# A change to a kernel

A Trainium2 kernel in Tile. Each change is traced through the code before it is run; then its result is given, and at the end why.

## The inputs

The reference program's inputs, by name, type and shape:

~~~text
x: float32 [128, 128, 128, 1]
L0_tok_w1: float32 [8, 8, 1, 64]
L0_tok_g1: float32 [64]
L0_tok_b1: float32 [64]
L0_tok_m1: float32 [64]
L0_tok_v1: float32 [64]
L0_tok_w2: float32 [4, 4, 64, 256]
L0_tok_g2: float32 [256]
L0_tok_b2: float32 [256]
L0_tok_m2: float32 [256]
L0_tok_v2: float32 [256]
L0_attn_Wq: float32 [256, 256]
L0_attn_Wk: float32 [256, 256]
L0_attn_Wv: float32 [256, 256]
L0_attn_w_mlp: float32 [32]
L0_attn_b_mlp: float32 [1]
L0_ffn_norm_w: float32 [256]
L0_ffn_router_w: float32 [4, 256]
L0_ffn_router_b: float32 [4]
L0_ffn_qkv_w: float32 [4, 192, 64]
L0_ffn_proj_w: float32 [4, 64, 64]
L0_ffn_proj_b: float32 [4, 64]
L0_ffn_out_w: float32 [256, 256]
L1_attn_Wq: float32 [256, 256]
L1_attn_bq: float32 [256]
L1_attn_Wk: float32 [256, 256]
L1_attn_bk: float32 [256]
L1_attn_Wv: float32 [256, 256]
L1_attn_bv: float32 [256]
L1_ffn_gate_w: float32 [256, 8]
L1_ffn_gate_b: float32 [8]
L1_ffn_w1: float32 [8, 256, 1024]
L1_ffn_b1: float32 [8, 1024]
L1_ffn_w2: float32 [8, 1024, 256]
L1_ffn_b2: float32 [8, 256]
~~~

## The kernel

This version passes the check below. Parts that the changes do not touch are left out, as marked.

~~~python
from contextlib import ExitStack
import numpy as np
import concourse.bass as bass
import concourse.tile as tile
from concourse import mybir
from concourse.bass_types import dram_disjoint_views
from concourse.masks import make_identity
from concourse._compat import with_exitstack
F32 = mybir.dt.float32
I32 = mybir.dt.int32
AF = mybir.ActivationFunctionType
ALU = mybir.AluOpType
AX = mybir.AxisListType
PSUM = bass.MemoryType.PSUM
DRAM = bass.MemoryType.DRAM
P = 128
B = 128
T = 64
D = 256
# ... lines 20 to 32 stand in the diff
        nc.vector.memset(self.nhalf, -0.5)
    def buffers(self, big):
        self.x0 = big.tile([P, B * T], F32, name="x0")
        self.x1 = big.tile([P, B * T], F32, name="x1")
    def halves(self, order):
        return [x.rearrange("p (t b) -> p t b", b=B) for x in (self.x0, self.x1)]
def bcast(ap, axis, n):
    v = ap.unsqueeze(axis)
    shape = list(v.shape)
    shape[axis] = n
    return v.to_broadcast(shape)
def ln_stats(c, pool, src, n, tag):
    nc = c.nc
    mv = pool.tile([P, n, 2], F32, tag=f"mv{tag}", name=f"mv{tag}")
    rs = pool.tile([P, n], F32, tag=f"rs{tag}", name=f"rs{tag}")
    st = pool.tile([P, n, 6], F32, tag=f"st{tag}", name=f"st{tag}")
    for i in range(n):
        nc.vector.bn_stats(st[:, i, :], src[:, i, :])
    for i in range(n):
        nc.vector.bn_aggr(mv[:, i, :], st[:, i, :])
    nc.vector.tensor_scalar_add(rs, mv[:, :, 1], LN_EPS)
    nc.gpsimd.tensor_tensor(rs, rs, c.nhalf[:, :n], ALU.pow)
    return mv, rs
def ln_chunk(c, pool, src, n, dst, tag):
    mv, rs = ln_stats(c, pool, src, n, tag)
    for i in range(n):
        c.nc.vector.tensor_scalar(
            dst[:, i, :], src[:, i, :], mv[:, i, 0:1], rs[:, i : i + 1], ALU.subtract, ALU.mult
        )
def transpose_chunk(c, psum, xn, t0, n, order):
    nc = c.nc
    dst = c.halves(order)
    for fc in range(2):
        for i0 in range(0, n, 4):
            pt = psum.tile([P, 4, B], F32, tag="pt", name="pt")
            for i in range(4):
                nc.tensor.transpose(pt[:, i, :], xn[:, i0 + i, fc * P : (fc + 1) * P], c.ident)
            nc.scalar.copy(dst[fc][:, t0 + i0 : t0 + i0 + 4, :], pt)
def tokenizer(c, x, w1, bn1, w2, bn2):
    tc, nc, h2 = c.tc, c.nc, c.h2
    with (
        tc.tile_pool(name="tw", bufs=1) as wp,
        tc.tile_pool(name="tx", bufs=3) as xp,
        tc.tile_pool(name="ta", bufs=6) as ap_,
        tc.tile_pool(name="tp1", bufs=3, space=PSUM) as ps1,
        tc.tile_pool(name="tp2", bufs=4, space=PSUM) as ps2,
    ):
# ... lines 80 to 83 left out
        for k in range(2):
            nc.scalar.dma_start(w1bd[k * 64 : (k + 1) * 64, k * 64 : (k + 1) * 64], w1)
            nc.scalar.dma_start(bnv1[k * 64 : (k + 1) * 64, :], bn1)
        w2s = wp.tile([P, 8, D], F32, name="w2s")
        for k in (0, 4):
            nc.scalar.dma_start(w2s[:, k : k + 4, :], w2[k : k + 4].rearrange("k p c -> p k c"))
        for k in range(2):
            nc.scalar.dma_start(bnv2[k * 64 : (k + 1) * 64], bn2)
        def scale_offset(bnv, shape, name):
            s = wp.tile(shape, F32, name=f"s{name}")
            o = wp.tile(shape, F32, name=f"o{name}")
            nc.vector.tensor_scalar_add(s, bnv(3), BN_EPS)
            nc.gpsimd.tensor_tensor(s, s, c.nhalf[:, 0 : shape[1]], ALU.pow)
# ... lines 97 to 103 left out
        def conv1(ph):
            xt = xp.tile([P, 8, B], F32, tag="xt", name="xt")
            nc.sync.dma_start(xt, x[ph])
            a = ap_.tile([P, 8, B], F32, tag="a", name="a")
            d = ap_.tile([P, 8, B], F32, tag="d", name="d")
            for hf in range(2):
                pa = ps1.tile([P, 4, B], F32, tag="pa", name="pa")
                nc.tensor.matmul(pa, w1bd, xt[:, hf * 4 : hf * 4 + 4, :], start=True, stop=True)
                nc.scalar.activation(
                    a[:, hf * 4 : hf * 4 + 4, :], pa, AF.Identity, bias=o1, scale=s1
# ... lines 114 to 118 left out
            inner[ph], outer[ph] = a, d
        def conv2(oh):
            rows = [(kh, 2 * oh - 1 + kh) for kh in range(4) if 0 <= 2 * oh - 1 + kh < 16]
            taps = [(k * 4 + kh, src[ph]) for kh, ph in rows for k, src in ((0, inner), (1, outer))]
            for ab in range(4):
                pc = ps2.tile([P, 8, B // 2], F32, tag="pc", name="pc")
                for n, (k, src) in enumerate(taps):
                    for par in range(2):
                        r = slice(par * 64, par * 64 + 64)
                        nc.tensor.matmul(
                            pc[r],
                            w2s[:, k, ab * 64 : ab * 64 + 64],
# ... lines 131 to 134 left out
                f = ab // 2 * 128 + oh * 16 + ab % 2 * 8
                o, i = h2[:, :, f : f + 8], pc.rearrange("p w n -> p n w")
                if ab % 2:
                    nc.vector.tensor_scalar(
                        o, i, s2[:, ab : ab + 1], o2[:, ab : ab + 1], ALU.mult, ALU.add
                    )
                else:
                    nc.scalar.activation(
                        o, i, AF.Identity, bias=o2[:, ab : ab + 1], scale=s2[:, ab : ab + 1]
                    )
        for ph in range(16):
            conv1(ph)
            if ph >= 2 and ph % 2 == 0:
                conv2(ph // 2 - 1)
        conv2(7)
def relu_attention(c, wqkv, wmlp, bmlp):
    tc, nc, h2 = c.tc, c.nc, c.h2
    NB = 16
    NP = NB // 2
    with (
        tc.tile_pool(name="aw", bufs=1) as wp,
        tc.tile_pool(name="an", bufs=2) as np_,
        tc.tile_pool(name="ab", bufs=2) as bp,
        tc.tile_pool(name="aat", bufs=1) as atp,
        tc.tile_pool(name="amv", bufs=3) as mvp,
        tc.tile_pool(name="amg", bufs=5) as mgp,
        tc.tile_pool(name="ae", bufs=3) as ep,
        tc.tile_pool(name="aps", bufs=2, space=PSUM) as pss,
        tc.tile_pool(name="apc", bufs=2, space=PSUM) as psc,
        tc.tile_pool(name="apq", bufs=3, space=PSUM) as psq,
        tc.tile_pool(name="apt", bufs=1, space=PSUM) as pst,
    ):
# ... lines 167 to 185 left out
        class Block:
            def __init__(self, b0):
                self.b0, self.p0 = b0, b0 // 2
                self.pc, self.q, self.ps = {}, {}, {}
            def statistics(self, half):
                if half == 0:
                    self.st = np_.tile([P, NP, 6], F32, tag="st", name="st")
# ... lines 193 to 196 left out
            def factors(self):
                self.rs = rs = np_.tile([P, NP], F32, tag="rs", name="rs")
# ... lines 199 to 204 left out
            def normal(self, n):
                if n == 0:
                    self.xn = np_.tile([P, NP, D], F32, tag="xn", name="xn", bufs=1)
                i = slice(n, n + 1)
                nc.scalar.activation(
                    self.xn[:, n], h2[:, self.p0 + n], AF.Identity, bias=self.nb[:, i], scale=self.rs[:, i]
                )
            def transpose(self, i):
                if i == 0:
                    self.xT = bp.tile([P, 2, NP, P], F32, tag="xT", name="xT")
                self.ps["x", i] = pt = psq.tile([P, 2, 2, P], F32, tag="pq", name="pt")
                for fc in range(2):
                    for n in range(2):
                        nc.tensor.transpose(
                            pt[:, fc, n], self.xn[:, 2 * i + n, fc * P : fc * P + P], c.ident
                        )
# ... lines 221 to 280 left out
            def outcome(self, hf):
                self.ps["o", hf] = po = [psq.tile([P, NP, T], F32, tag="pq", name="po") for _ in range(2)]
                for n in range(NP):
                    for g in range(4):
                        for par in range(2):
                            r = slice(par * 64, par * 64 + 64)
                            f = (hf * 4 + g) * 32
                            nc.tensor.matmul(
                                po[par][g * 32 : g * 32 + 32, n],
                                self.v[r, n, f : f + 32],
                                self.at[r, n % 2 * 32 + n // 2 * 8 + hf * 4 + g, :],
                                start=True,
                                stop=True,
                            )
# ... lines 295 to 298 left out
            def back(self, hf, i):
                self.ps["h", hf, i] = pt = psq.tile([P, 4, P], F32, tag="pq", name="pto")
# ... lines 301 to 304 left out
            def added(self, hf, i):
                p0 = self.p0 + 4 * i
                hv = h2[:, p0 : p0 + 4].rearrange("p n (d g) -> p n g d", g=8)[:, :, hf * 4 : hf * 4 + 4]
                pt = self.ps.pop(("h", hf, i))
                nc.vector.tensor_add(hv, hv, pt.rearrange("p n (g d) -> p n g d", d=32))
        class Chunk:
            def __init__(self, blk, q0):
                self.blk, self.q0, self.parts, self.m = blk, q0, {}, {}
                self.pc = blk.pc.pop(q0)
                self.pq = self.pc[:, : 2 * NB * 8].rearrange("p (c i t) -> p c i t", c=2, i=NB)
                self.q = blk.q.pop(q0)
# ... lines 316 to 332 left out
            def add(self, i0, hf, last=False):
# ... lines 334 to 351 left out
            def transpose(self):
                self.pt = pt = pst.tile([P, 8, 64], F32, tag="pt", name="pt")
                rows = c.ident.rearrange("p (a b r) -> p b a r", b=2, r=32)
                for j in range(8):
                    for par in range(2):
                        nc.tensor.matmul(
                            pt[par * 64 : par * 64 + 64, j], self.e[:, j], rows[:, par], start=True, stop=True
                        )
            def transposed(self):
                blk, q0 = self.blk, self.q0
                if q0 == 0:
                    blk.at = atp.tile([P, 64, T], F32, tag="at", name="at")
                nc.scalar.copy(blk.at[:, :, q0 : q0 + 8], self.pt.rearrange("p q c -> p c q"))
        blocks = [Block(b0) for b0 in range(0, B, NB)]
# ... lines 366 to 489 left out
def expert_attention(c, hd, normw, wr, br, wqkv, wvT, wproj, bproj, wout):
    tc, nc, h2 = c.tc, c.nc, c.h2
    SCALE = float(1.0 / np.sqrt(np.float32(32)))
    NP = B // 2
    NB = 4
    with (
        tc.tile_pool(name="fw", bufs=1) as wp,
        tc.tile_pool(name="fb", bufs=3) as bp,
        tc.tile_pool(name="fn", bufs=2) as np_,
        tc.tile_pool(name="fv", bufs=3) as vp,
        tc.tile_pool(name="fe", bufs=4) as ep,
        tc.tile_pool(name="fps", bufs=2, space=PSUM) as pss,
        tc.tile_pool(name="fpq", bufs=4, space=PSUM) as psq,
    ):
# ... lines 504 to 522 left out
        one = wp.tile([P, NB], F32, name="one")
# ... lines 524 to 538 left out
        pb = psq.tile([4, D], F32, tag="pq", name="pb")
        for fc in range(2):
# ... lines 541 to 550 left out
        class Block:
            def __init__(self, p0):
                self.p0, self.gT = p0, gTs[p0 // NB % 3]
            def statistics(self, n0):
                if n0 == 0:
                    self.mv = np_.tile([P, NB, 2], F32, tag="mv", name="mv")
                    self.st = np_.tile([P, NB, 6], F32, tag="st", name="st")
# ... lines 558 to 560 left out
            def factors(self):
                self.rs = rs = np_.tile([P, NB], F32, tag="rs", name="rs")
# ... lines 563 to 575 left out
            def normal(self, n):
                if n == 0:
                    self.xn = np_.tile([P, NB, D], F32, tag="xn", name="xn")
                hn, i, g = h2[:, self.p0 + n, :], slice(n, n + 1), nc.gpsimd
                g.tensor_scalar(
                    self.xn[:, n, :], hn, self.mv[:, n, 0:1], self.ra[:, i], ALU.subtract, ALU.mult
                )
                g.tensor_scalar(hn, hn, self.rs[:, i], self.mr[:, i], ALU.mult, ALU.subtract)
            def transpose(self, fc):
                self.pt = psq.tile([P, NB, P], F32, tag="pq", name="ptx")
                for n in range(NB):
                    nc.tensor.transpose(self.pt[:, n], self.xn[:, n, fc * P : fc * P + P], c.ident)
# ... lines 588 to 616 left out
        class Pair:
            def __init__(self, p, blk):
                self.p, self.n, self.blk = p, p % NB, blk
                self.xT = blk.xT[:, :, p % NB, :]
                self.e, self.sm, self.pT = {}, {}, {}
                self.qk = vp.tile([P, 4, 2, 2, P], F32, tag="qk", name="qk", bufs=2)
                self.v = vp.tile([P, 4, 2, D], F32, tag="v", name="v")
# ... lines 624 to 672 left out
            def exponents(self, x):
                nc.scalar.activation(self.e[x], self.e[x], AF.Exp, scale=SCALE)
            def sums(self, x):
                nc.vector.tensor_reduce(self.sm[x], self.e[x], AX.X, ALU.add)
                nc.vector.reciprocal(self.sm[x], self.sm[x])
            def weights(self, x):
                e, sm = self.e[x], self.sm[x]
                s2 = sm.rearrange("p (m e) -> p m e", e=2)
                nc.gpsimd.tensor_mul(s2, s2, bcast(self.blk.gate[:, self.n, x::2], 1, 8))
                nc.gpsimd.tensor_mul(e, e, bcast(sm, 2, T))
            def transposed(self, x):
                e = self.e.pop(x)
                self.pT[x] = pT = ep.tile([P, 2, 4, P], F32, tag="pT", name="pT")
                for h in range(2):
                    pt = psq.tile([P, 4, P], F32, tag="pq", name="pt")
                    for cq in range(4):
                        i = h * 8 + cq * 2
                        nc.tensor.transpose(
                            pt[:, cq, :], e[:, i : i + 2, :].rearrange("p e s -> p (e s)"), c.ident
                        )
                    nc.scalar.copy(pT[:, h], pt)
            def mixed(self):
                pz = psq.tile([P, 2, P], F32, tag="pq", name="pz")
                for fc in range(2):
                    for j in range(2):
                        t = slice(j * 64, j * 64 + 64)
# ... lines 699 to 709 left out
            def output(self):
                p = self.p
                po = psq.tile([P, D], F32, tag="pq", name="po")
                for fc in range(2):
                    nc.tensor.matmul(po, self.z[:, fc], wo[:, fc, :], start=(fc == 0), stop=False)
                nc.tensor.matmul(po, self.blk.gT, bn[:, self.n, :], start=False, stop=True)
                nc.vector.tensor_add(h2[:, p], h2[:, p], po)
                if p % 4 == 3:
                    nc.sync.dma_start(
                        hd[2 * p - 6 : 2 * p + 2].rearrange("(n b) t f -> (b t) n f", b=2),
                        h2[:, p - 3 : p + 1],
                    )
        blocks = [Block(p0) for p0 in range(0, NP, NB)]
        work = {}
        def at(n, place, f, *a):
            key = (n, place) if n >= 0 else "first"
            work.setdefault(key, []).append(lambda: f(*a))
        for b, x in enumerate(blocks):
# ... lines 728 to 731 left out
            for k in range(NB):
                at(n - 8 + k, "POOL", x.normal, k)
# ... lines 734 to 744 left out
        def do(key):
            for step in work.pop(key, ()):
                step()
        do("first")
        with tc.manual_schedule():
            old, cur = None, Pair(0, blocks[0])
            for fc in range(2):
                cur.queries_keys(fc)
                cur.values(fc)
            for p in range(NP):
                new = Pair(p + 1, blocks[(p + 1) // NB]) if p + 1 < NP else None
# ... lines 756 to 758 left out
                cur.scores()
                cur.less_max(0)
                cur.less_max(1)
# ... lines 762 to 765 left out
                cur.exponents(0)
                if new:
                    new.queries_keys(1)
                cur.exponents(1)
                cur.sums(0)
                cur.weights(0)
                do((p, "DVE"))
                do((p, "ACT2"))
                cur.sums(1)
                cur.weights(1)
                do((p, "DVE2"))
                do((p, "POOL"))
                if old:
                    old.mixed()
                if new:
                    new.values(0)
                    new.values(1)
                if old:
                    old.output()
                do((p, "PE"))
                old, cur = cur, new
            for x in range(2):
                old.transposed(x)
            old.mixed()
            do((NP, "ACT"))
            old.output()
        assert not work
def linear_attention(c, hd, wqkv, bqkv):
    tc, nc, h = c.tc, c.nc, c.h
    with (
        tc.tile_pool(name="ln", bufs=2) as np_,
# ... lines 797 to 805 stand in the diff
        tc.tile_pool(name="lw", bufs=1) as wp,
        tc.tile_pool(name="ls", bufs=1) as sp,
        tc.tile_pool(name="lpq", bufs=2, space=PSUM) as psq,
        tc.tile_pool(name="lpv", bufs=2, space=PSUM) as psv,
        tc.tile_pool(name="lps", bufs=1, space=PSUM) as pss,
        tc.tile_pool(name="lpo", bufs=2, space=PSUM) as pso,
    ):
        w = wp.tile([P, 2, 3 * D], F32, name="w")
        nc.sync.dma_start(w, wqkv.rearrange("(c p) n -> p c n", p=P))
        bs = wp.tile([P, 3 * D], F32, name="bs")
        nc.scalar.dma_start(bs, bqkv.partition_broadcast(P))
        ones = wp.tile([P, P], F32, name="ones")
        nc.gpsimd.memset(ones, 1.0)
        am = wp.tile([P, P], F32, name="am")
        nc.gpsimd.memset(am, 0.0)
        for hp in range(4):
            q = wp.tile([P, 16, D], F32, tag="q", name="q")
            k = wp.tile([P, 16, D], F32, tag="k", name="k")
            v = wp.tile([P, 16, D], F32, tag="v", name="v")
            for i in range(0, 16, 2):
                pv = psv.tile([P, 2, D], F32, tag="pv", name="pv")
                for j in range(2):
                    t = hp * 16 + i + j
# ... lines 829 to 843 left out
                nc.vector.tensor_add(v[:, i : i + 2, :], pv, bcast(bs[:, 2 * D : 3 * D], 1, 2))
            q3 = q.rearrange("p t (g d) -> p (t g) d", d=32)
            st = sp.tile([P, P], F32, tag="st", name="st")
            mc = sp.tile([P, 1], F32, tag="mc", name="mc")
            dg = sp.tile([P, P], F32, tag="dg", name="dg")
            nc.vector.tensor_reduce(st, q3, AX.X, ALU.max)
            pm = pss.tile([P, P], F32, tag="pm", name="pm")
            nc.tensor.transpose(pm, st, c.ident)
            nc.vector.tensor_reduce(mc, pm, AX.X, ALU.max)
            nc.vector.tensor_scalar_mul(dg, c.ident, mc)
            pb = pss.tile([P, P], F32, tag="pm", name="pb")
            nc.tensor.matmul(pb, ones, dg, start=True, stop=True)
            nc.vector.tensor_sub(q3, q3, bcast(pb, 2, 32))
            nc.scalar.activation(q3, q3, AF.Exp)
            nc.vector.tensor_reduce(st, q3, AX.X, ALU.add)
            pr = pss.tile([P, P], F32, tag="pm", name="pr")
            nc.tensor.matmul(pr, ones, st, start=True, stop=True)
# ... lines 861 to 866 left out
            for hh in range(2):
                nc.vector.tensor_reduce(ks[:, hh], kr[:, hh], AX.X, ALU.max)
            for hh in range(2):
                nc.vector.tensor_sub(k4[:, hh], k4[:, hh], bcast(ks[:, hh], 1, T))
            nc.scalar.activation(k, k, AF.Exp)
            for hh in range(2):
                nc.vector.tensor_reduce(ks[:, hh], kr[:, hh], AX.X, ALU.add)
            nc.vector.reciprocal(ks, ks)
            for hh in range(2):
                nc.gpsimd.tensor_mul(k4[:, hh], k4[:, hh], bcast(ks[:, hh], 1, T))
            k3 = k.rearrange("p t (g d) -> p (t g) d", d=32)
            v3 = v.rearrange("p t (g d) -> p (t g) d", d=32)
            pa = pss.tile([P, P], F32, tag="pa", name="pa")
            for d in range(32):
                nc.tensor.matmul(pa, k3[:, :, d], q3[:, :, d], start=(d == 0), stop=(d == 31))
            for hh in range(2):
                r = slice(hh * 64, hh * 64 + 64)
                nc.vector.tensor_mul(am[r, r], pa[r, r], rq[r, r])
            vT = sp.tile([P, 32, B], F32, tag="vT", name="vT")
            for d0 in range(0, 32, 4):
                pt = psq.tile([P, 4, B], F32, tag="pq", name="pt")
                for d in range(4):
                    nc.tensor.transpose(pt[:, d, :], v3[:, :, d0 + d], c.ident)
                nc.scalar.copy(vT[:, d0 : d0 + 4, :], pt)
            for d0 in range(0, 32, 4):
                po = pso.tile([P, 4, 2, T], F32, tag="po", name="po")
                for d in range(4):
# ... lines 894 to 917 stand in the diff
            tc.tile_pool(name="mnp", bufs=3, space=PSUM) as npp,
            tc.tile_pool(name="mgp", bufs=1, space=PSUM) as gpp,
# ... lines 920 to 927 stand in the diff
                        for fc in range(2):
                            nc.tensor.transpose(
                                pt[:, j, fc, :], xc[:, i + j, fc * P : fc * P + P], c.ident
                            )
                    xt = np_.tile([P, 2, 2, B], F32, tag="xt", name="xt")
                    nc.scalar.copy(xt, pt)
                    for j in range(2):
                        for fc in range(2):
                            nc.tensor.matmul(
                                pl[:, t0 + i + j, :],
                                xt[:, j, fc, :],
                                wgs[:, fc, :],
                                start=(fc == 0),
                                stop=(fc == 1),
                            )
            def g8(name):
# ... lines 944 to 951 stand in the diff
            nc.scalar.activation(pb, pb, AF.Exp)
            nc.vector.tensor_reduce(m, pb, AX.X, ALU.add)
# ... lines 954 to 967 stand in the diff
                nc.vector.tensor_tensor_scan(cs[:, :, e], one, oh[:, :, e], 0.0, ALU.mult, ALU.add)
            before = gp.tile([P, P], F32, name="before")
            nc.gpsimd.memset(before, 1.0)
# ... lines 971 to 1119 stand in the diff
    o["x"] = x.transpose(2, 5, 3, 6, 4, 1, 0).reshape(16, P, 8, B)
    o["w1"] = i["L0_tok_w1"].reshape(64, 64)
    o["bn1"] = np.stack([i[f"L0_tok_{k}1"] for k in "gbmv"], axis=1)
    w2 = i["L0_tok_w2"].reshape(4, 4, 64, 8, 2, 8, 2).transpose(0, 1, 2, 4, 6, 3, 5).reshape(4, 4, 64, D)
    o["w2"] = np.concatenate([w2[:, 1:3], w2[:, 0::3]], axis=0).reshape(8, P, D)
    bn2 = np.stack([i[f"L0_tok_{k}2"] for k in "gbmv"], axis=0)
    o["bn2"] = bn2.reshape(4, 8, 2, 8, 2).transpose(1, 3, 0, 2, 4).reshape(64, 4, 4)
    q, k, v = (i[f"L0_attn_W{n}"].T for n in "qkv")
    v = v.reshape(D, 32, 8).transpose(0, 2, 1).reshape(D, D)
    o["wqkv0"] = np.concatenate([q, k, v], axis=1)
    o["wmlp"] = i["L0_attn_w_mlp"].reshape(32, 1)
    o["bmlp"] = i["L0_attn_b_mlp"]
    o["normw"] = i["L0_ffn_norm_w"].reshape(2, P).T
    o["wr"] = i["L0_ffn_router_w"].T
    o["br"] = i["L0_ffn_router_b"]
    w = i["L0_ffn_qkv_w"].reshape(4, 3, 64, 64)
    o["wqkvf"] = w[:, :2].transpose(3, 1, 0, 2).reshape(64, 512)
    o["wvf"] = w[:, 2].reshape(8, 32, 64).transpose(1, 0, 2)
    o["wproj"] = i["L0_ffn_proj_w"].reshape(4, 64, 2, 32).transpose(3, 0, 2, 1).reshape(32, 8, 64)
    o["bproj"] = i["L0_ffn_proj_b"].T
    o["wout"] = i["L0_ffn_out_w"].T
# ... lines 1141 to 1148 stand in the diff
    from concourse.bass_utils import run_bass_kernel_spmd
    nc = bacc.Bacc("TRN2", target_bir_lowering=False, num_devices=1)
    arrays = layout(**{k: np.asarray(v) for k, v in inputs.items()})
    aps = {
        k: nc.dram_tensor(f"in_{k}", v.shape, mybir.dt.from_np(v.dtype), kind="ExternalInput").ap()
        for k, v in arrays.items()
    }
    out = nc.dram_tensor("out", (B, T, D), F32, kind="ExternalOutput").ap()
    with tile.TileContext(nc) as tc:
        vit_tower(tc, aps, out)
    r = run_bass_kernel_spmd(nc, [{f"in_{k}": v for k, v in arrays.items()}], core_ids=[0])
    return r.results[0]["out"]
~~~

## The check

Each version is built for the chip and then run in the instruction-level simulator with its race detector on. The run must end, and the outputs must be finite and agree with the reference within bounds. A version can fail by a data race, a semaphore race, a deadlock, NaN or inf, wrong values, a read of memory that it has not written, or a refusal by the build. The simulator fills memory that was never written with NaN and refuses most reads of bytes that still belong to an earlier tile. Tile gives a tile its slot at its first write; tiles of one tag take their slots in the order in which the code first writes them, while other ready work may be reordered; a deadlock over slots is found when the kernel is built.

## Change 1, to the kernel above

~~~diff
--- before.py
+++ after.py
@@ -20,13 +20,17 @@
 LN_EPS = 1e-5
 BN_EPS = 1e-3
 E, CAP, F = 8, 1280, 1024
+BLK = 256
+NBLK = (B * T + E * (BLK - 1)) // BLK
+NTILE = NBLK * BLK // P
 class Ctx:
     def __init__(self, tc, const):
         nc = tc.nc
         self.tc, self.nc = tc, nc
-        self.gf = const.tile([P, T], F32, name="gf")
-        self.sidx = const.tile([P, T], I32, name="sidx")
-        self.gidx = const.tile([P, T], I32, name="gidx")
+        self.rin = const.tile([P, NTILE], I32, name="rin")
+        self.rout = const.tile([P, NTILE], I32, name="rout")
+        self.rgf = const.tile([P, NTILE], F32, name="rgf")
+        self.bexp = const.tile([P, NBLK + 1], I32, name="bexp")
         self.ident = const.tile([P, P], F32, name="ident")
         make_identity(nc, self.ident)
         self.nhalf = const.tile([P, T], F32, name="nhalf")
@@ -797,9 +801,9 @@
         tc.tile_pool(name="lnp", bufs=4, space=PSUM) as npp,
     ):
         for t0 in range(0, T, 8):
-            (nc.sync if t0 % 16 else nc.scalar).dma_start(h[:, t0 : t0 + 8, :], hd[:, t0 : t0 + 8, :])
+            (nc.sync if t0 % 16 else nc.scalar).dma_start(h[:, t0 : t0 + 8, 0:D], hd[:, t0 : t0 + 8, :])
             xn = np_.tile([P, 8, D], F32, tag="xn", name="xn")
-            ln_chunk(c, np_, h[:, t0 : t0 + 8, :], 8, xn, "a")
+            ln_chunk(c, np_, h[:, t0 : t0 + 8, 0:D], 8, xn, "a")
             transpose_chunk(c, npp, xn, t0, 8, "tb")
     xT = c.halves("tb")
     with (
@@ -894,24 +898,15 @@
                     nc.tensor.matmul(
                         po[:, d].rearrange("p h n -> p (h n)"), vT[:, d0 + d, :], am, start=True, stop=True
                     )
-                hv = h.rearrange("p n (g d) -> p d g n", d=32)[:, d0 : d0 + 4, 2 * hp : 2 * hp + 2, :]
+                hv = h[:, :, 0:D].rearrange("p n (g d) -> p d g n", d=32)[:, d0 : d0 + 4, 2 * hp : 2 * hp + 2, :]
                 nc.vector.tensor_add(hv, hv, po)
-def zero_rows(c, zp, buf):
-    nc = c.nc
-    z = zp.tile([P, 512], F32, name="z")
-    nc.gpsimd.memset(z, 0.0)
-    zr = buf[0 : E * CAP, :].rearrange("(p n r) f -> p n (r f)", p=P, r=2)
-    for n in range(0, 40, 4):
-        nc.sync.dma_start(zr[:, n : n + 4, :], bcast(z, 1, 4))
-def route(c, buf, wg, bg):
+def route(c, out, hx, wg, bg):
     tc, nc, h = c.tc, c.nc, c.h
-    gf, sidx, gidx = c.gf, c.sidx, c.gidx
     with tc.tile_pool(name="mr", bufs=1) as rp:
         bgs = rp.tile([P, E], F32, name="bgs")
         nc.sync.dma_start(bgs, bg.partition_broadcast(P))
         wgs = rp.tile([P, 2, E], F32, name="wgs")
         nc.sync.dma_start(wgs, wg.rearrange("(c p) e -> p c e", p=P))
-        xn = [x.rearrange("p (t f) -> p t f", f=D) for x in (c.x0, c.x1)]
         with (
             tc.tile_pool(name="mn", bufs=2) as np_,
             tc.tile_pool(name="mg", bufs=1) as gp,
@@ -920,8 +915,27 @@
         ):
             pl = gpp.tile([P, T, E], F32, name="pl")
             for t0 in range(0, T, 8):
-                xc = xn[t0 // 32][:, t0 % 32 : t0 % 32 + 8, :]
-                ln_chunk(c, np_, h[:, t0 : t0 + 8, :], 8, xc, "a")
+                hc = h[:, t0 : t0 + 8, :]
+                st = np_.tile([P, 8, 6], F32, tag="st", name="st")
+                for i in range(8):
+                    nc.vector.bn_stats(st[:, i, :], hc[:, i, 0:D])
+                for i in range(8):
+                    nc.vector.bn_aggr(hc[:, i, D : D + 2], st[:, i, :])
+                rs = hc[:, :, D + 1]
+                nc.vector.tensor_scalar_add(rs, rs, LN_EPS)
+                nc.gpsimd.tensor_tensor(rs, rs, c.nhalf[:, :8], ALU.pow)
+                nc.sync.dma_start(hx[:, t0 : t0 + 8, :], hc)
+                nc.scalar.dma_start(out[:, t0 : t0 + 8, :], hc[:, :, 0:D])
+                xc = np_.tile([P, 8, D], F32, tag="xc", name="xc")
+                for i in range(8):
+                    nc.vector.tensor_scalar(
+                        xc[:, i, :],
+                        hc[:, i, 0:D],
+                        hc[:, i, D : D + 1],
+                        hc[:, i, D + 1 : D + 2],
+                        ALU.subtract,
+                        ALU.mult,
+                    )
                 for i in range(0, 8, 2):
                     pt = npp.tile([P, 2, 2, B], F32, tag="pt", name="pt")
                     for j in range(2):
@@ -944,8 +958,19 @@
                 return gp.tile([P, T, E], F32, name=name)
             def g1(name):
                 return gp.tile([P, T], F32, name=name)
-            pb, oh, cs, ten = g8("pb"), g8("oh"), g8("cs"), g8("ten")
-            m, e0, pos, kept, tr = g1("m"), g1("e0"), g1("pos"), g1("kept"), g1("tr")
+            def steps(name, pattern, shape, base=0, rows=0):
+                t = gp.tile(shape, F32, name=name)
+                nc.gpsimd.iota(
+                    t, pattern, base=base, channel_multiplier=rows, allow_small_or_imprecise_dtypes=True
+                )
+                return t
+            ten = steps("ten", [[0, T], [-1, E]], [P, T, E], base=E)
+            blk = steps("blk", [[1, NBLK], [0, E]], [P, NBLK, E])
+            step = steps("step", [[BLK, CAP // BLK], [0, E]], [P, CAP // BLK, E])
+            lo = steps("lo", [[1, P]], [P, P])
+            token = steps("token", [[1, T]], [P, T], base=1, rows=T)
+            pb, oh, cs, ex = g8("pb"), g8("oh"), g8("cs"), g8("ex")
+            m, gf, pos, kept = g1("m"), g1("gf"), g1("pos"), g1("kept")
             nc.vector.tensor_add(pb, pl, bcast(bgs, 1, T))
             nc.vector.tensor_reduce(m, pb, AX.X, ALU.max)
             nc.vector.tensor_sub(pb, pb, bcast(m, 2, E))
@@ -954,14 +979,10 @@
             nc.vector.reciprocal(m, m)
             nc.vector.tensor_mul(pb, pb, bcast(m, 2, E))
             nc.vector.tensor_reduce(gf, pb, AX.X, ALU.max)
-            nc.gpsimd.iota(
-                ten, [[0, T], [-1, E]], base=E, channel_multiplier=0, allow_small_or_imprecise_dtypes=True
-            )
             nc.vector.tensor_tensor(oh, pb, bcast(gf, 2, E), ALU.is_equal)
             nc.vector.tensor_mul(oh, oh, ten)
             nc.vector.tensor_reduce(m, oh, AX.X, ALU.max)
             nc.vector.tensor_tensor(oh, ten, bcast(m, 2, E), ALU.is_equal)
-            nc.vector.tensor_scalar(e0, m, -float(CAP), float(E * CAP), ALU.mult, ALU.add)
             one = g1("one")
             nc.vector.memset(one, 1.0)
             for e in range(E):
@@ -971,149 +992,227 @@
             nc.gpsimd.affine_select(
                 before, before, [[1, P]], ALU.is_gt, 0.0, base=0, channel_multiplier=-1
             )
-            pp = gpp.tile([P, E], F32, name="pp")
-            nc.tensor.matmul(pp, before, cs[:, T - 1, :], start=True, stop=True)
-            nc.vector.tensor_add(cs, cs, bcast(pp, 1, T))
+            ones = gp.tile([P, P], F32, name="ones")
+            nc.gpsimd.memset(ones, 1.0)
+            pp = gpp.tile([P, 2, E], F32, name="pp")
+            nc.tensor.matmul(pp[:, 0], before, cs[:, T - 1, :], start=True, stop=True)
+            nc.tensor.matmul(pp[:, 1], ones, cs[:, T - 1, :], start=True, stop=True)
+            full = gp.tile([P, CAP // BLK, E], F32, name="full")
+            nblk = gp.tile([P, E], F32, name="nblk")
+            end = gp.tile([P, E], F32, name="end")
+            first = gp.tile([P, E], F32, name="first")
+            past = gp.tile([P, NBLK, E], F32, name="past")
+            be = gp.tile([P, NBLK + 1], F32, name="be")
+            nc.vector.tensor_tensor(full, bcast(pp[:, 1], 1, CAP // BLK), step, ALU.is_gt)
+            nc.vector.tensor_reduce(nblk, full.rearrange("p n e -> p e n"), AX.X, ALU.add)
+            nc.vector.tensor_tensor_scan(end, one[:, 0:E], nblk, 0.0, ALU.mult, ALU.add)
+            nc.vector.tensor_tensor(past, blk, bcast(end, 1, NBLK), ALU.is_ge)
+            nc.vector.tensor_reduce(be[:, 0:NBLK], past, AX.X, ALU.add)
+            nc.vector.tensor_scalar_min(be[:, 0:NBLK], be[:, 0:NBLK], float(E - 1))
+            nc.vector.tensor_copy(be[:, NBLK : NBLK + 1], end[:, E - 1 : E])
+            nc.vector.tensor_copy(c.bexp, be)
+            nc.vector.tensor_sub(first, end, nblk)
+            nc.vector.tensor_scalar_mul(first, first, float(BLK))
+            nc.vector.tensor_add(cs, cs, bcast(pp[:, 0], 1, T))
             nc.vector.tensor_mul(cs, cs, oh)
             nc.vector.tensor_reduce(pos, cs, AX.X, ALU.add)
+            nc.vector.tensor_scalar(kept, pos, float(CAP), None, ALU.is_le)
+            nc.vector.tensor_mul(ex, oh, bcast(first, 1, T))
+            nc.vector.tensor_reduce(m, ex, AX.X, ALU.add)
+            nc.vector.tensor_add(pos, pos, m)
+            nc.vector.tensor_mul(pos, pos, kept)
             nc.vector.tensor_scalar_add(pos, pos, -1.0)
-            nc.vector.tensor_scalar(kept, pos, float(CAP), None, ALU.is_lt)
-            nc.vector.tensor_mul(gf, gf, kept)
-            nc.gpsimd.iota(
-                tr, [[1, T]], base=E * CAP, channel_multiplier=T, allow_small_or_imprecise_dtypes=True
-            )
-            nc.vector.tensor_add(m, e0, pos)
-            nc.vector.tensor_sub(m, m, tr)
-            nc.vector.tensor_mul(m, m, kept)
-            nc.vector.tensor_add(m, m, tr)
-            nc.vector.tensor_copy(sidx, m)
-            nc.vector.tensor_scalar_min(pos, pos, float(CAP - 1))
-            nc.vector.tensor_add(pos, pos, e0)
-            nc.vector.tensor_copy(gidx, pos)
-        views = dram_disjoint_views(buf, T)
-        for t in range(T):
-            nc.gpsimd.indirect_dma_start(
-                out=views[t],
-                out_offset=bass.IndirectOffsetOnAxis(ap=sidx[:, t : t + 1], axis=0),
-                in_=xn[t // 32][:, t % 32, :],
-                in_offset=None,
-            )
-def experts(c, buf, ybuf, w1, b1, w2, b2):
+            row = gp.tile([P, 3, T], I32, name="row")
+            at = gp.tile([P, 2, T], F32, name="at")
+            nc.vector.tensor_copy(row[:, 0], pos)
+            nc.vector.tensor_single_scalar(row[:, 1], row[:, 0], 7, ALU.arith_shift_right)
+            nc.vector.tensor_single_scalar(row[:, 2], row[:, 0], P - 1, ALU.bitwise_and)
+            nc.vector.tensor_copy(at, row[:, 1:3])
+            pi = gpp.tile([P, 2, NTILE], F32, name="pi")
+            NQ = 4
+            for t0 in range(0, T, T // NQ):
+                ts = slice(t0, t0 + T // NQ)
+                lh = np_.tile([P, T // NQ, P], F32, tag="lh", name="lh")
+                hh = np_.tile([P, T // NQ, NTILE], F32, tag="hh", name="hh")
+                hv = np_.tile([P, T // NQ, 2, NTILE], F32, tag="hv", name="hv")
+                nc.vector.tensor_tensor(
+                    hh, bcast(lo[:, 0:NTILE], 1, T // NQ), bcast(at[:, 0, ts], 2, NTILE), ALU.is_equal
+                )
+                nc.vector.tensor_tensor(
+                    lh, bcast(lo, 1, T // NQ), bcast(at[:, 1, ts], 2, P), ALU.is_equal
+                )
+                nc.gpsimd.tensor_mul(hv[:, :, 0], hh, bcast(token[:, ts], 2, NTILE))
+                for i in range(T // NQ):
+                    nc.scalar.activation(
+                        hv[:, i, 1], hh[:, i], AF.Copy, scale=gf[:, t0 + i : t0 + i + 1]
+                    )
+                for i in range(T // NQ):
+                    nc.tensor.matmul(
+                        pi,
+                        lh[:, i],
+                        hv[:, i],
+                        start=(t0 + i == 0),
+                        stop=(t0 + i == T - 1),
+                    )
+            id1 = gp.tile([P, NTILE], F32, name="id1")
+            off = gp.tile([P, NTILE], F32, name="off")
+            nc.vector.tensor_copy(id1, pi[:, 0])
+            nc.vector.tensor_copy(c.rgf, pi[:, 1])
+            nc.vector.tensor_scalar(c.rin, id1, -1.0, 0.0, ALU.add, ALU.max)
+            nc.vector.tensor_scalar(off, id1, 0.0, float(2 * B * T), ALU.is_equal, ALU.mult)
+            nc.vector.tensor_add(off, off, id1)
+            nc.vector.tensor_scalar_add(c.rout, off, -1.0)
+def experts(c, out, hx, w1, w2, b2):
     tc, nc = c.tc, c.nc
-    NT = 5
+    EN = mybir.EngineType
+    hrows = hx.rearrange("b t f -> (b t) f")
+    views = dram_disjoint_views(out.rearrange("b t f -> (b t) f"), NTILE)
+    why = "an expert's number, from a sum of at most 8 and capped at 7"
     with (
-        tc.tile_pool(name="ew", bufs=2) as wp,
+        tc.tile_pool(name="ew", bufs=1) as wp,
         tc.tile_pool(name="ex", bufs=2) as xp,
         tc.tile_pool(name="ept", bufs=2, space=PSUM) as pst,
-        tc.tile_pool(name="eph", bufs=2, space=PSUM) as psh,
-        tc.tile_pool(name="epo", bufs=2, space=PSUM) as pso,
+        tc.tile_pool(name="eph", bufs=3, space=PSUM) as psh,
+        tc.tile_pool(name="epo", bufs=3, space=PSUM) as pso,
+        ExitStack() as nest,
     ):
-        for e in range(E):
-            w1s = wp.tile([P, 2, F], F32, tag="w1", name="w1s")
-            nc.sync.dma_start(w1s, w1[e].rearrange("(c p) f -> p c f", p=P))
-            w2s = wp.tile([P, 8, D], F32, tag="w2", name="w2s")
-            nc.scalar.dma_start(w2s, w2[e].rearrange("(c p) f -> p c f", p=P))
-            b1s = wp.tile([P, 8], F32, tag="b1", name="b1s")
-            nc.sync.dma_start(b1s, b1[e])
-            b2s = wp.tile([P, D], F32, tag="b2", name="b2s")
-            nc.scalar.dma_start(b2s, b2[e].partition_broadcast(P))
-            for hf in range(2):
-                r0 = e * CAP + hf * NT * P
-                xr = xp.tile([P, NT, D], F32, tag="xr", name="xr")
+        def ring(n, shape, name):
+            return [wp.tile(shape, F32, name=f"{name}{i}") for i in range(n)]
+        w1r, w2r, b2r = ring(3, [P, 2 * F + 8], "w1s"), ring(3, [P, 8, D], "w2s"), ring(3, [P, D], "b2s")
+        gr, xtr = ring(3, [P, 2, D + 2], "g"), ring(2, [P, 2, BLK], "xt")
+        class Block:
+            def __init__(self, n):
+                self.n = n
+                self.w1, self.w2, self.b2, self.g = (x[n % 3] for x in (w1r, w2r, b2r, gr))
+                self.xt = xtr[n % 2]
+            def load(self):
+                n = self.n
+                e = nc.values_load(
+                    c.bexp[0:1, n : n + 1],
+                    engines=[EN.SP],
+                    min_val=0,
+                    max_val=E - 1,
+                    skip_runtime_bounds_check_because=why,
+                )
+                nc.sync.dma_start(self.w1, w1[bass.ds(e, 1)].rearrange("o p f -> p (o f)"))
                 nc.sync.dma_start(
-                    xr, buf[r0 : r0 + NT * P, :].rearrange("(n p) f -> p n f", p=P)
+                    self.w2, w2[bass.ds(e, 1)].rearrange("o p (c f) -> p (o c) f", f=D)
                 )
-                xt = xp.tile([P, 2, NT, P], F32, tag="xt", name="xt")
-                for n in range(NT):
-                    pt = pst.tile([P, 2, P], F32, tag="pt", name="pt")
+                nc.sync.dma_start(
+                    self.b2, b2[bass.ds(e, 1)].rearrange("o f -> (o f)").partition_broadcast(P)
+                )
+                for r in range(2):
+                    i = 2 * n + r
+                    nc.gpsimd.indirect_dma_start(
+                        out=self.g[:, r, :],
+                        out_offset=None,
+                        in_=hrows,
+                        in_offset=bass.IndirectOffsetOnAxis(ap=c.rin[:, i : i + 1], axis=0),
+                    )
+            def normal(self):
+                self.xn = xp.tile([P, 2, D], F32, tag="xn", name="xn")
+                for r in range(2):
+                    nc.vector.tensor_scalar(
+                        self.xn[:, r, :],
+                        self.g[:, r, 0:D],
+                        self.g[:, r, D : D + 1],
+                        self.g[:, r, D + 1 : D + 2],
+                        ALU.subtract,
+                        ALU.mult,
+                    )
+            def transpose(self):
+                pt = pst.tile([P, 2, 2, P], F32, tag="pt", name="pt")
+                for r in range(2):
                     for fc in range(2):
-                        nc.tensor.transpose(pt[:, fc, :], xr[:, n, fc * P : fc * P + P], c.ident)
-                    nc.vector.tensor_copy(xt[:, :, n, :], pt)
-                hT = xp.tile([P, 8, 2, NT * 64], F32, tag="hT", name="hT")
-                for f in range(8):
-                    ph = psh.tile([P, 2, 512], F32, tag="ph", name="ph")
-                    for n in range(2):
+                        nc.tensor.transpose(
+                            pt[:, fc, r, :], self.xn[:, r, fc * P : fc * P + P], c.ident
+                        )
+                nc.vector.tensor_copy(self.xt, pt.rearrange("p c r n -> p c (r n)"))
+            def hidden(self):
+                self.hT = xp.tile([P, 8, BLK], F32, tag="hT", name="hT")
+                for f in range(0, 8, 2):
+                    ph = psh.tile([P, 2, BLK], F32, tag="ph", name="ph")
+                    for j in range(2):
                         for fc in range(2):
+                            w0 = fc * F + (f + j) * P
                             nc.tensor.matmul(
-                                ph[:, n, 0 : NT * 64],
-                                w1s[:, fc, f * P : f * P + P],
-                                xt[:, fc].rearrange("p n r -> p (n r)")[
-                                    :, n * NT * 64 : (n + 1) * NT * 64
-                                ],
-                                start=(fc == 0),
-                                stop=(fc == 1),
+                                ph[:, j], self.w1[:, w0 : w0 + P], self.xt[:, fc], start=(fc == 0), stop=(fc == 1)
                             )
-                    nc.scalar.activation(
-                        hT[:, f], ph[:, :, 0 : NT * 64], AF.Relu, bias=b1s[:, f : f + 1]
-                    )
-                yr = xp.tile([P, NT, D], F32, tag="yr", name="yr")
-                for n in range(NT):
+                    for j in range(2):
+                        nc.scalar.activation(
+                            self.hT[:, f + j],
+                            ph[:, j],
+                            AF.Relu,
+                            bias=self.w1[:, 2 * F + f + j : 2 * F + f + j + 1],
+                        )
+            def outcome(self):
+                y = xp.tile([P, 2, D], F32, tag="y", name="y")
+                for r in range(2):
                     po = pso.tile([P, D], F32, tag="po", name="po")
                     for f in range(8):
                         nc.tensor.matmul(
-                            po,
-                            hT[:, f].rearrange("p n r -> p (n r)")[:, n * P : n * P + P],
-                            w2s[:, f, :],
-                            start=(f == 0),
-                            stop=(f == 7),
+                            po, self.hT[:, f, r * P : r * P + P], self.w2[:, f, :], start=(f == 0), stop=(f == 7)
                         )
-                    nc.vector.tensor_add(yr[:, n, :], po, b2s)
-                nc.scalar.dma_start(
-                    ybuf[r0 : r0 + NT * P, :].rearrange("(n p) f -> p n f", p=P), yr
-                )
-def collect(c, ybuf, out):
-    tc, nc, h = c.tc, c.nc, c.h
-    gf, gidx = c.gf, c.gidx
-    NG = 8
-    with tc.tile_pool(name="o", bufs=3) as op:
-        for t0 in range(0, T, NG):
-            y = op.tile([P, NG, D], F32, tag="y", name="y")
-            for i in range(NG):
-                nc.gpsimd.indirect_dma_start(
-                    out=y[:, i, :],
-                    out_offset=None,
-                    in_=ybuf,
-                    in_offset=bass.IndirectOffsetOnAxis(ap=gidx[:, t0 + i : t0 + i + 1], axis=0),
-                )
-            for i in range(NG):
-                nc.scalar.activation(
-                    y[:, i, :], y[:, i, :], AF.Copy, scale=gf[:, t0 + i : t0 + i + 1]
-                )
-            nf = op.tile([P, NG, D], I32, tag="nf", name="nf")
-            a = op.tile([P, NG, D], F32, tag="a", name="a")
-            b = op.tile([P, NG, D], F32, tag="b", name="b")
-            nc.vector.tensor_scalar(nf, y, 0.0, 0.0, ALU.mult, ALU.not_equal)
-            nc.vector.tensor_scalar(a, y, 0.0, 1e4, ALU.max, ALU.min)
-            nc.vector.tensor_scalar(b, y, 0.0, -1e4, ALU.min, ALU.max)
-            nc.vector.tensor_add(a, a, b)
-            nc.vector.copy_predicated(y, nf, a)
-            nc.vector.tensor_add(y, y, h[:, t0 : t0 + NG, :])
-            nc.sync.dma_start(out[:, t0 : t0 + NG, :], y)
+                    nc.vector.tensor_add(y[:, r, :], po, self.b2)
+                for r in range(2):
+                    i = 2 * self.n + r
+                    nc.scalar.activation(y[:, r, :], y[:, r, :], AF.Copy, scale=c.rgf[:, i : i + 1])
+                nf = xp.tile([P, 2, D], I32, tag="nf", name="nf")
+                a = xp.tile([P, 2, D], F32, tag="a", name="a")
+                b = xp.tile([P, 2, D], F32, tag="b", name="b")
+                nc.vector.tensor_scalar(nf, y, 0.0, 0.0, ALU.mult, ALU.not_equal)
+                nc.vector.tensor_scalar(a, y, 0.0, 1e4, ALU.max, ALU.min)
+                nc.vector.tensor_scalar(b, y, 0.0, -1e4, ALU.min, ALU.max)
+                nc.vector.tensor_add(a, a, b)
+                nc.vector.copy_predicated(y, nf, a)
+                nc.vector.tensor_add(y, y, self.g[:, :, 0:D])
+                for r in range(2):
+                    i = 2 * self.n + r
+                    nc.gpsimd.indirect_dma_start(
+                        out=views[i],
+                        out_offset=bass.IndirectOffsetOnAxis(ap=c.rout[:, i : i + 1], axis=0),
+                        in_=y[:, r, :],
+                        in_offset=None,
+                        bounds_check=B * T - 1,
+                        oob_is_err=False,
+                    )
+        count = nc.values_load(c.bexp[0:1, NBLK : NBLK + 1])
+        blocks = [Block(n) for n in range(NBLK)]
+        blocks[0].load()
+        blocks[1].load()
+        blocks[0].normal()
+        blocks[0].transpose()
+        for n, cur in enumerate(blocks):
+            if n >= CAP // BLK:
+                nest.enter_context(tc.If(count > n))
+            if n + 2 < NBLK:
+                blocks[n + 2].load()
+            cur.hidden()
+            if n + 1 < NBLK:
+                blocks[n + 1].normal()
+                blocks[n + 1].transpose()
+            cur.outcome()
 @with_exitstack
 def vit_tower(ctx: ExitStack, tc: tile.TileContext, a, out):
     const = ctx.enter_context(tc.tile_pool(name="const", bufs=1))
     dram = ctx.enter_context(tc.tile_pool(name="dram", bufs=1, space=DRAM))
     c = Ctx(tc, const)
-    buf = dram.tile([E * CAP + B * T, D], F32, name="buf")
-    ybuf = dram.tile([E * CAP, D], F32, name="ybuf")
     hd = dram.tile([B, T, D], F32, name="hd")
+    hx = dram.tile([B, T, D + 2], F32, name="hx")
     with tc.tile_pool(name="stream", bufs=1) as sp:
         c.h2 = sp.tile([P, B // 2, D], F32, name="h2")
         tokenizer(c, a["x"], a["w1"], a["bn1"], a["w2"], a["bn2"])
         relu_attention(c, a["wqkv0"], a["wmlp"], a["bmlp"])
-        with tc.tile_pool(name="z", bufs=1) as zp:
-            zero_rows(c, zp, buf)
-            expert_attention(
-                c, hd, a["normw"], a["wr"], a["br"], a["wqkvf"], a["wvf"], a["wproj"], a["bproj"], a["wout"]
-            )
+        expert_attention(
+            c, hd, a["normw"], a["wr"], a["br"], a["wqkvf"], a["wvf"], a["wproj"], a["bproj"], a["wout"]
+        )
     with tc.tile_pool(name="h", bufs=1) as hp:
-        c.h = hp.tile([P, T, D], F32, name="h")
+        c.h = hp.tile([P, T, D + 2], F32, name="h")
         with tc.tile_pool(name="big", bufs=1) as big:
             c.buffers(big)
             linear_attention(c, hd, a["wqkv1"], a["bqkv1"])
-            route(c, buf, a["wg"], a["bg"])
-        experts(c, buf, ybuf, a["we1"], a["be1"], a["we2"], a["be2"])
-        collect(c, ybuf, out)
+        route(c, out, hx, a["wg"], a["bg"])
+    experts(c, out, hx, a["we1"], a["we2"], a["be2"])
 def layout(**i):
     o = {}
     x = i["x"].reshape(B // 2, 2, 16, 8, 8, 2, 8)
@@ -1141,8 +1240,10 @@
     o["wqkv1"] = np.concatenate([i[f"L1_attn_W{n}"].T for n in "qkv"], axis=1)
     o["bqkv1"] = np.concatenate([i[f"L1_attn_b{n}"] for n in "qkv"])
     o["wg"], o["bg"] = i["L1_ffn_gate_w"], i["L1_ffn_gate_b"]
-    o["we1"], o["we2"], o["be2"] = i["L1_ffn_w1"], i["L1_ffn_w2"], i["L1_ffn_b2"]
-    o["be1"] = i["L1_ffn_b1"].reshape(8, 8, P).transpose(0, 2, 1)
+    w = i["L1_ffn_w1"].reshape(8, 2, P, F).transpose(0, 2, 1, 3).reshape(8, P, 2 * F)
+    o["we1"] = np.concatenate([w, i["L1_ffn_b1"].reshape(8, 8, P).transpose(0, 2, 1)], axis=2)
+    o["we2"] = i["L1_ffn_w2"].reshape(8, 8, P, D).transpose(0, 2, 1, 3).reshape(8, P, 8 * D)
+    o["be2"] = i["L1_ffn_b2"]
     return {k: np.ascontiguousarray(v) for k, v in o.items()}
 def kernel(**inputs):
     import concourse.bacc as bacc
~~~

### Trace

1. Hunks in order.
- Constants: `BLK`=256, `NBLK`=(8192+2040)//256=39, `NTILE`=78. `Ctx` swaps gf/sidx/gidx for `rin`, `rout`, `rgf` [128,78] and `bexp` [128,40].
- `linear_attention`: load, layer norm and `hv` use `h[..., 0:D]`.
- `zero_rows` removed; `route` takes `out`, `hx`.
- `route` loop: statistics go into h columns 256 and 257; stores to `hx` and `out`; new tags `st`, `xc`.
- Five iota tables; `gf` becomes local.
- Routing: PSUM `pp` [128,2,8], `pi` [128,2,78]; tags `lh`, `hh`, `hv`; writes `rin`, `rout`, `rgf`, `bexp`.
- `experts`: rings in `ew`, register-indexed weight loads, gathers from `hx`, scatters to `out`, nested `tc.If`; `collect` removed.
- `vit_tower`: `hx` added, h widened to 258, `route` outside `big`, `experts` outside `h`.
- `layout`: `we1` [8,128,2056], `we2` [8,128,2048].

2. Are h columns 256:258 read unwritten? In `linear_attention` the printed accesses stop at `0:D`; `(g d)` with d=32 splits 256 columns. In `route`, `bn_aggr(hc[:, i, D : D + 2], ...)` writes both columns for all 8 rows of each chunk, `rs` is rewritten in place, and only then comes `dma_start(hx[:, t0 : t0 + 8, :], hc)`. Eight chunks fill `hx` and `out` wholly.

3. SBUF. With `big`: x0+x1 64 KiB, h 64·258·4=66048 bytes, 512 more than before; q, k, v 48 KiB, vT 16 KiB, w and bs 9 KiB, small tiles about 3 KiB. Constants grow from 768 to about 1120 bytes. The printed sum is near 205 KiB, which is within 5 KiB of the roughly 208 KiB that the Trainium skill, "SBUF — State Buffer", gives as usable. In bytes: 65536+66048+49152+16384+6144+3072+512 (ones)+512 (am)+512 (st)+512 (dg)+32 (mc)+512 (ident)+256 (nhalf)+1120 = 210304, against about 212,800. `rq` and `ks` are allocated in lines left out. With `rq` read as [128,128] (512 bytes), about 2 KiB stays for `ks`. The growth is about 860 bytes; this cannot be closed from printed lines. `route`, without `big`: h 64.5, `xc` 16, `xt` 4, `lh` 16, `hh` 9.75, `hv` 19.5, `mg` near 20 KiB: ample. `experts`: rings 3·(8224+8192+1024+2064)+4096 ≈ 61 KiB plus `ex` 2·(2+8+2+2+2+2)=36 KiB.

4. PSUM. `route`: `mnp` 3 banks; `pl` 2048 bytes, `pp` 64, `pi` 624, one bank each: 6. `experts`: 2+3+3=8, `pt` and `ph` 2048 bytes, `po` 1024. `pp[:, 0]` and `pp[:, 1]` are two closed groups; the Trainium skill, "PSUM — Partial Sum Buffer", states that a starting matmul clears bits, not data, so `pp[:, 0]` survives. `pi` is one group of 64 matmuls, 156 columns, start only at `t0 + i == 0`. `ph[:, 0]` stops before `ph[:, 1]` starts.

5. Block arithmetic. `step` holds 0,256,…,1024; `full` = total > step, so `nblk` = min(5, ceil(total/256)). Totals 2000,300,0,… give 5,2,0; `end` 5,7,7; `first` 0,1280,1792. `past` counts experts with `end` ≤ block: block 4 gives 0, block 5 gives 1, block 7 skips the empty expert; blocks past the end give 8, capped to 7. The count is at most 39 by the constant, and at least 5: the largest expert has ≥1024 tokens, and 8192 tokens either give one expert over 1024 (5 blocks) or all exactly 1024 (32 blocks). Unconditional blocks 0..4 are therefore real.

6. Rows. `pos` is 1-based here, so `is_le CAP` equals the old `pos-1 < CAP`. Kept row = first+pos−1 ≤ 9983; shift gives tile 0..77, mask gives partition. A dropped token has pos=−1: `arith_shift_right` by 7 gives −1, which matches no entry of `lo[:, 0:78]`, so `hh` is zero; its `lh` hit at 127 multiplies zeros. `pi[r,0,tile]` = `token` = 64p+t+1, one term per cell since rows are unique; values ≤ 8192 are exact. `rin` = max(id−1,0) indexes `(b t)` rows. Padding: `rin`=0, `rgf`=0, `rout`=16383 > `bounds_check` 8191, skipped under `oob_is_err=False`. The repeated 16383 is never written. Dropped tokens keep the h stored in step 2, as the old gf·kept=0 gave.

7. Operand legality. The shifts read and write I32 `row`. `full`, `cs`, `id1`, `rgf`, `y` each take one PSUM input on VectorE. GpSimd touches only SBUF (`hv`, `hh`, `token`, `rs`). Indirect DMAs are issued from gpsimd with matching F32 types; row width 258 on both sides of the gathers. All pointer scalars are F32 starting at partition 0. `Copy` with pointer scale appears in the old `collect` with the same operand forms, and the Trainium skill, "ScalarE: Activation LUTs", allows per-partition scale operands.

8. Ring trips. n=0: load 2 into slot 2, hidden 0 (`xt0`), normal/transpose 1 (`xt1`), outcome 0 reads `g0`. n=1: load 3 into slot 0, traced after outcome 0's reads of `w2s0`, `b2s0`, `g0`; transpose 2 overwrites `xt0` after hidden 0. n=20: load 22 into slot 1, last read by block 19. n=37: no load, normal 38; n=38: hidden and outcome only. The rings are single named tiles living through the pool, so Tile orders each rewrite behind the traced readers.

9. Do conditionals leave a tile unwritten? The `If`s nest: reaching trip n means all earlier trips ran. Block n's load ran at trip n−2, its `xt` at n−1. `xn`, `hT`, `y`, `nf`, `a`, `b` and the PSUM tiles are written and read within one trip; only ring tiles cross an `If` edge. With count=33, trip 32 loads block 34: expert 7, `rin` columns 68, 69 are zero, valid and unused. `nest` is entered last and closes before the pools.

10. DRAM order. Scatters use `views[i]`, 78 views declared disjoint; unique `rout` makes that true. Is a scatter ordered after the plain stores to `out` on the scalar queue? No data path links them: scatters take their data from `hx` and their rows from `rout`, not from the `out` store. The old code relied on views being ordered against whole-buffer accesses: `zero_rows` wrote `buf`, views scattered into it, plain reads followed. That served a DRAM pool tile; `out` is an external tensor, and the tracking of it lies in unprinted builder code. An indirect link exists: the `out` stores read h, h is released only after its readers finish, and `experts` tiles open after pool `h` closes; whether they reuse its bytes is not shown. Gathers from `hx`, a pool tile, follow its stores by ordinary tracking.

11. Weights. `we1[e,p,c·1024+f]` = w1[e,128c+p,f] matches `w0 = fc * F + ...`; bias columns 2048..2055 match `2 * F + f + j`; `we2` unpacks as `(o c) f`. `e` lives only on SP, which issues all three loads; 39 such values plus `count` raise a register question on which the Trainium skill does not say.

12. Weighing. No printed line shows a certain fault. Open risks, in order met: builder refusal (registers, 34 nested `If`s, the tight `linear_attention` space), then the scatter to `out` against the earlier store. The riskiest new access is that scatter; `bounds_check=B * T - 1` closes its padding rows and step 6 its uniqueness, while its order rests on Tile's tracking. The version is expected to pass.

Verdict before the run: it passes the check (chance of passing: 66 in 100).

### Result

The version passed the check. It also gave the right result on a Trainium2 chip.

## Why change 1 passed

A near version deadlocked:

~~~text
DeadlockException: Deadlock detected!
Tile w1s_26649 (needed by I-26645, BassTileConditionalBlock from kernel.py::1078) is waiting for a slot of tag 'w1' of pool 'ew' (bufs=3); all of that tag's slots are held by w1s_26368, w1s_26461, w1s_26555.
If the tiles on a line above must be live at the same time, raise bufs= for their tag or give some of them another tag.
  line 1258, in kernel: with tile.TileContext(nc) as tc:
~~~

From that version to this one:

~~~diff
--- before.py
+++ after.py
@@ -1070,6 +1070,5 @@
     why = "an expert's number, from a sum of at most 8 and capped at 7"
     with (
-        tc.tile_pool(name="ew", bufs=3) as wp,
-        tc.tile_pool(name="eg", bufs=3) as gp,
+        tc.tile_pool(name="ew", bufs=1) as wp,
         tc.tile_pool(name="ex", bufs=2) as xp,
         tc.tile_pool(name="ept", bufs=2, space=PSUM) as pst,
@@ -1078,7 +1077,13 @@
         ExitStack() as nest,
     ):
+        def ring(n, shape, name):
+            return [wp.tile(shape, F32, name=f"{name}{i}") for i in range(n)]
+        w1r, w2r, b2r = ring(3, [P, 2 * F + 8], "w1s"), ring(3, [P, 8, D], "w2s"), ring(3, [P, D], "b2s")
+        gr, xtr = ring(3, [P, 2, D + 2], "g"), ring(2, [P, 2, BLK], "xt")
         class Block:
             def __init__(self, n):
                 self.n = n
+                self.w1, self.w2, self.b2, self.g = (x[n % 3] for x in (w1r, w2r, b2r, gr))
+                self.xt = xtr[n % 2]
             def load(self):
                 n = self.n
@@ -1090,15 +1095,11 @@
                     skip_runtime_bounds_check_because=why,
                 )
-                self.w1 = wp.tile([P, 2 * F + 8], F32, tag="w1", name="w1s")
                 nc.sync.dma_start(self.w1, w1[bass.ds(e, 1)].rearrange("o p f -> p (o f)"))
-                self.w2 = wp.tile([P, 8, D], F32, tag="w2", name="w2s")
                 nc.sync.dma_start(
                     self.w2, w2[bass.ds(e, 1)].rearrange("o p (c f) -> p (o c) f", f=D)
                 )
-                self.b2 = wp.tile([P, D], F32, tag="b2", name="b2s")
                 nc.sync.dma_start(
                     self.b2, b2[bass.ds(e, 1)].rearrange("o f -> (o f)").partition_broadcast(P)
                 )
-                self.g = gp.tile([P, 2, D + 2], F32, tag="g", name="g")
                 for r in range(2):
                     i = 2 * n + r
@@ -1127,5 +1128,4 @@
                             pt[:, fc, r, :], self.xn[:, r, fc * P : fc * P + P], c.ident
                         )
-                self.xt = xp.tile([P, 2, BLK], F32, tag="xt", name="xt")
                 nc.vector.tensor_copy(self.xt, pt.rearrange("p c r n -> p c (r n)"))
             def hidden(self):
~~~

The exposed place is the loop in `experts`, where each trip from `n >= CAP // BLK` opens another `tc.If(count > n)` inside the last. Tiles of block n+2 are written in trip n and read in trip n+2, so they cross `If` edges.

The near version made them per block, as `self.w1 = wp.tile(..., tag="w1", name="w1s")` with `bufs=3`. Its build reported a `w1s` tile needed by a `BassTileConditionalBlock`, with all three slots of tag 'w1' held. The message gives no block numbers; likely these are blocks 5, 6 and 7, since block 4's `w1` is last read in trip 4, before any `If`. Trip 5 is the first conditional one. Tiles of blocks 5 and 6 were written outside it and are read inside it, and block 7 is loaded inside it. The rule comes from the message: tiles of a tag that must be live together need as many slots. Likely the holders' slots do not come free for a tile needed inside the block.

`ring(3, [P, 2 * F + 8], "w1s")` and its fellows make fourteen tiles once, before any `If`, each with its own name under `bufs=1`. Blocks index them by `n % 3` and `n % 2`. All fourteen are first written by trip 0, so reuse is a rewrite, not a slot request. Tagged tiles such as `xn`, `hT`, `y` stay within one trip.

The trace in hindsight. Steps 8 and 9 decided it: "only ring tiles cross an `If` edge", each a single named tile. They closed ordering and unwritten reads but did not name the slot deadlock. Step 5 holds: 8192 tokens over 8 experts average 1024, so either one expert exceeds 1024 and gets 5 blocks or all have exactly 1024, and "`end` 5,7,7" with totals 2000, 300 also recounts. Step 3 has "about 860 bytes": 512 + (1120 − 768) = 864. Steps 3, 10 and 11 rested on left-out lines or builder code. The pass settles space, registers, the 34 nested `If`s and the race check on `out`; the chip run gave right values.

To carry over. When a software-pipelined loop is put under nested `tc.If` blocks, list the tiles written in one trip and read in a later one. Check that these are allocated once outside the conditionals rather than drawn per trip from a tag's slots, or that their tag has a slot for each of them.
